# A change to a kernel

A Trainium2 kernel in raw Bass. Each change is traced through the code before it is run; then its result is given, and at the end why.

## The inputs

From the reference program:

~~~python
kernel_name = 'mk_vit_tower_cls_d1_tok_img768_r4_e47f2f'
~~~

The reference program's inputs, by name, type and shape:

~~~text
x: float32 [8, 3, 64, 64]
cls_tok: float32 [1, 1, 192]
L0_tok_W0: float32 [64, 48]
L0_tok_b0: float32 [64]
L0_tok_W1: float32 [64, 192]
L0_tok_b1: float32 [64]
L0_tok_W2: float32 [64, 768]
L0_tok_b2: float32 [64]
L0_tok_Wf: float32 [192, 192]
L0_tok_bf: float32 [192]
L0_tok_idx0: int32 [4096]
L0_tok_idx1: int32 [1024]
L0_tok_idx2: int32 [256]
L0_attn_A_real: float32 [192, 64]
L0_attn_A_imag: float32 [192, 64]
L0_attn_B_mat: float32 [192, 64]
L0_attn_C_mat: float32 [192, 64]
L0_attn_log_delta: float32 [192]
L0_ffn_w_fc: float32 [192, 6144]
L0_ffn_w_proj: float32 [6144, 192]
L0_ffn_w_gate: float32 [192, 8]
~~~

## The kernel

This version passes the check below. Parts that the changes do not touch are left out, as marked.

~~~python
import numpy as np
from contextlib import ExitStack
import concourse.bass as bass
from concourse import mybir
F32 = mybir.dt.float32
BF16 = mybir.dt.bfloat16
F16 = mybir.dt.float16
I32 = mybir.dt.int32
U32 = mybir.dt.uint32
ALU = mybir.AluOpType
ACT = mybir.ActivationFunctionType
AX = mybir.AxisListType
P = 128
B, CH, IMG = 8, 3, 64
D = 192
EMB = 64
GP = 16
NT = 256
L = NT + 1
D2 = D - P
NS = 64
TA, TB = 32, 8
CG = P // TA
NG = D // CG
XP = 8
F0 = 48
ROW0, ROW2 = 64, 64 + F0
assert ROW2 + 16 == P
NF = 256
NFFT = 2 * NF
KT = 4
H, NE = 768, 8
HT = H // P
TILES = 2 * B + 1
ROWS = B * L
NBLK = (2 * ROWS + NE * (P - 1)) // P
XW = D + NE
WC = 1024
N_FC, N_PJ = NE * H, NE * HT * D
# ... lines 40 to 46 stand in the diff
    return [n for n in (first, first + 1) if n < UNITS]
assert D * N_FC // P == N_PJ == BOUND_PIECES * WC
EPS = 1e-5
MAGIC = 1.5 * 2.0 ** 23
TWO_PI = 6.2831845
LOWEST = -3.0e38
assert NBLK == 40 and NBLK % 8 == 0
HALF_ROWS = 1024
assert ROWS - HALF_ROWS < 2048
XS_RING, O_RING = 5, 6
_WIDTHS = [("ident", P), ("ltri", P), ("iota_s", P), ("iota_b", NBLK), ("off", 6), ("ids", 2 * TILES),
           ("valid", TILES), ("ew", NE), ("eidx", NE), ("sgn", B * TA), ("cmask", CG), ("regroup", P), ("row0", B), ("half0", B), ("ones", B), ("strips", B), ("row_no", 2), ("steps", TB), ("lead", 2)]
COL = {}
_at = 0
for _name, _w in _WIDTHS:
    COL[_name] = (_at, _at + _w)
    _at += _w
NCONST = _at
def shape_constants():
    c = np.zeros((P, NCONST), np.float32)
    def put(name, a):
        c[:, COL[name][0]:COL[name][1]] = a
    p = np.arange(P)
    put("ident", np.eye(P))
    put("ltri", p[:, None] < p[None, :])
    put("iota_s", p[None, :])
    put("iota_b", np.arange(NBLK)[None, :])
    low = (p < NS)[:, None]
    put("off", np.where(low, [[0.25, 0.25, 0.5, 0.25, 0.0, 0.25]], [[0.0, 0.5, 0.75, 0.25, 0.0, 0.0]]))
    rows = np.zeros((P, TILES), np.int64)
# ... lines 77 to 130 left out
def bc(ap, axis, n):
    v = ap.unsqueeze(axis)
    shape = list(v.shape)
    shape[axis] = n
    return v.broadcast_to(shape)
def vit_layer(nc, t, out):
    with ExitStack() as ctx:
# ... lines 138 to 161 left out
        hroom = sb("hroom", [P, 2 * B * D])
# ... lines 163 to 193 left out
        blk_units = sb("blk_units", [P, NBLK], I32)
# ... lines 195 to 271 left out
        ohs = ohs_f.bitcast(F16).rearrange("p (n s k) -> p n s k", n=2, k=TILES)
# ... lines 273 to 277 left out
        iota16 = iota_f.bitcast(F16).rearrange("p (s k) -> p s k", k=TILES)
# ... lines 279 to 282 left out
        xs = xs_f.rearrange("p (k w) -> p k w", w=XW)
# ... lines 284 to 320 left out
        TILE_ORDER = [8 * lt + b for c in range(B // 2) for lt in range(2) for b in (2 * c, 2 * c + 1)] + [2 * B]
# ... lines 322 to 335 left out
        piece_high, piece_low = sem("piece_high"), sem("piece_low")
        xhigh_ready, xlow_ready = sem("xhigh_ready"), sem("xlow_ready")
# ... lines 338 to 362 left out
        y_ps, h2_ready, x_ready = sem("y_ps"), sem("h2_ready"), sem("x_ready")
        ylast_ps, h2last_ready, xlast_ready = sem("ylast_ps"), sem("h2last_ready"), sem("xlast_ready")
# ... lines 365 to 370 left out
        oh_ready, rank_ps, pick_ready, slot_ps = (sem("oh_ready"), sem("rank_ps"),
                                                              sem("pick_ready"), sem("slot_ps"))
        expert_ready, idx_ready = sem("expert_ready"), sem("idx_ready")
        base_out, x_out = sem("base_out"), sem("x_out")
        xs_clear, start_ready = sem("xs_clear"), sem("start_ready")
# ... lines 376 to 401 left out
        def _(sp):
            sp.dma_start(id1[:, :], t["id1"]).then_inc(id1_in, 16)
            sp.dma_start(id0[:, :], t["id0"]).then_inc(id0_in, 16)
            for n, name in enumerate(("a_real", "a_imag", "b_mat", "c_mat")):
# ... lines 406 to 423 left out
            for rows in (slice(0, ROW0), slice(ROW2, P)):
# ... lines 425 to 430 left out
            for n in range(8, 2 * BOUND_PIECES):
                bound_load(n)
            sp.wait_ge(raw0_in[1], 16 * GP)
            sp.dma_start(fwd[:, :, :], t["fwd"]).then_inc(four_in, 16)
            sp.dma_start(inv[:, :, :], t["inv"]).then_inc(four_in, 16)
            sp.wait_ge(gate_zero, 2)
            sp.dma_start(wga[:, 0:NE], t["w_gate"][0:P, :]).then_inc(four_in, 16)
            sp.dma_start(wgb[:, 0:NE], t["w_gate"][P:D, :]).then_inc(four_in, 16)
            def unit_loads_of(e, kinds=range(3)):
                at = e * H
                for n in [3 * e + kind for kind in kinds]:
                    before = [m for m in range(e) if UNIT_ROOM[m] == UNIT_ROOM[e]]
                    if before:
                        sp.wait_ge(piece_low, 3 * before[-1] + n % 3 + 1)
                    if n % 3 == 0:
                        sp.dma_start(unit_buffer(n), t["w_fc"][0:P, at:at + H]).then_inc(unit_in(n), 16)
                    elif n % 3 == 1:
                        for k in range(2):
                            sp.dma_start(unit_buffer(n)[D2 * k:D2 * k + D2], t["w_fc"][P:D, at:at + H]).then_inc(unit_in(n), 16)
                    else:
                        sp.dma_start(unit_buffer(n), t["w_proj"][:, e * HT * D:(e + 1) * HT * D]).then_inc(unit_in(n), 16)
            sp.wait_ge(bound_taken, 2 * BOUND_PIECES)
            sp.wait_ge(h_sb, 9)
            unit_loads_of(0)
            unit_loads_of(1)
            sp.wait_ge(uhat_ps, B)
            unit_loads_of(2)
            sp.wait_ge(h2_ready, B)
            sp.wait_ge(h2last_ready, 1)
# ... lines 460 to 476 stand in the diff
                sp.wait_ge(row_in[i % O_RING], 16 * (i // O_RING + 1))
                sp.sem_inc(landed, 1)
        @block.gpsimd
        def _(pool):
            nc.gpsimd.memset(y2t[:, :, :], 0.0).then_inc(edge_zero, 1)
            nc.gpsimd.memset(mhalf[:, :], -0.5).then_inc(edge_zero, 1)
            nc.gpsimd.memset(wga[:, :], 0.0).then_inc(gate_zero, 1)
            nc.gpsimd.memset(wgb[:, :], 0.0).then_inc(gate_zero, 1)
            pool.wait_ge(id1_in, 16)
            for g in range(8):
                nc.gpsimd.indirect_dma_start(raw1[:, g, :], None, t["px1"], bass.IndirectOffsetOnAxis(
                    ap=id1[:, g:g + 1].bitcast(U32), axis=0)).then_inc(raw1_in, 16)
            pool.wait_ge(id0_in, 16)
            for half in range(2):
                for g in range(GP):
                    nc.gpsimd.indirect_dma_start(
                        raw0[:, half, g * B * 3:(g + 1) * B * 3], None, t["px0"], bass.IndirectOffsetOnAxis(
                            ap=id0[:, half * GP + g:half * GP + g + 1].bitcast(U32), axis=0)).then_inc(raw0_in[half], 16)
            def root(n):
                pool.wait_ge(veps_ready, n + 1)
                nc.gpsimd.tensor_tensor(root_tiles(rstd, n), root_tiles(veps, n), root_tiles(mhalf, n),
                                        ALU.pow).then_inc(rstd_ready, 1)
            pool.wait_ge(edge_zero, 3)
            for n in range(6):
                root(n)
            def x_low(k):
                pool.wait_ge(xhigh_ready, k + 1)
                whole, parts = x_tiles(k)
                nc.gpsimd.tensor_tensor(parts[..., D:D + D2], whole[..., P:D], parts[..., P:D], ALU.subtract)
                nc.gpsimd.tensor_tensor(parts[..., D + D2:D + D2 + P], whole[..., 0:P], parts[..., 0:P],
                                        ALU.subtract).then_inc(xlow_ready, 1)
            root(6)
            for k in range(B // 2):
                root(7 + k)
                x_low(k)
            x_low(B // 2)
            def gather(i):
                r = i % XS_RING
                nc.gpsimd.indirect_dma_start(xs[:, r, :], None, x_rows, bass.IndirectOffsetOnAxis(
                    ap=idx[:, i:i + 1].bitcast(U32), axis=0), bounds_check=ROWS - 1,
                    oob_is_err=False).then_inc(xs_in[r], 16)
            def scatter(i):
                pool.wait_ge(landed, pool.value_load(blk_si[0:1, i:i + 1], min_val=1, max_val=NBLK + 1))
                pool.sem_inc(turn_taken, 1)
                pool.wait_ge(o_ready, i + 1)
# ... lines 522 to 527 stand in the diff
            for i in range(XS_RING):
                gather(i)
            pool.wait_ge(start_ready, 1)
            for i in range(NBLK):
                scatter(i)
                if i + XS_RING < NBLK:
                    pool.wait_ge(gate_seen, 2 * i + 2)
                    gather(i + XS_RING)
            pool.wait_ge(landed, NBLK + 1)
        @block.scalar
        def _(act):
            act.dma_start(ssm[:, 4, :], t["log_delta"].partition_broadcast(P)).then_inc(logd_in, 16)
            act.dma_start(cst[:, :], t["consts"]).then_inc(const_in, 16)
            act.dma_start(id2[:, :], t["id2"].rearrange("p q -> (p q)").partition_broadcast(P)).then_inc(id2_in, 16)
            act.dma_start(px2[:, :, :], t["px2"].rearrange("(k p) n -> p k n", p=P)).then_inc(px2_in, 16)
            act.wait_ge(abs_ready, 1)
            nc.scalar.activation(sm[:, 1], sm[:, 0], ACT.Exp, scale=-1.0).then_inc(e_ready, 1)
            act.wait_ge(w_ready, 1)
            nc.scalar.activation(sm[:, 3], sm[:, 2], ACT.Ln).then_inc(ln_ready, 1)
            act.wait_ge(rate_ready, 1)
            nc.scalar.activation(sm[:, 8], rate, ACT.Exp)
            nc.scalar.activation(sm[:, 12], rate, ACT.Exp, scale=float(NT)).then_inc(env1_ready, 1)
            for b in range(TB):
                ins = nc.scalar.activation(ye[:, :, b], rate, ACT.Exp, scale=float(b))
            ins.then_inc(yenv_ready, 1)
            def xenvelopes():
                for a in range(TA):
                    ins = nc.scalar.activation(xtab[:, a], rate, ACT.Exp, scale=float(TB * a))
                    if a % XP == XP - 1:
                        ins.then_inc(xenv_ready, 1)
# ... lines 558 to 608 left out
            def fused(half):
# ... lines 610 to 614 left out
                if half == 0:
                    act.wait_ge(h_copied, B // 2)
                    nc.scalar.activation(h[0:1, 0], bc(cls_row[:, :], 1, B), ACT.Copy).then_inc(h_sb, 4)
# ... lines 618 to 648 left out
            def high_parts(*units):
                for n in units:
                    act.wait_ge(unit_in(n), unit_loads(n))
                    high, _, scale = unit_parts(n)
                    nc.scalar.activation(high, unit_buffer(n), ACT.Copy, scale=scale).then_inc(piece_high, 1)
            def first_norm(c):
                act.wait_ge(nmr_ready, c)
                for lt in range(2):
                    for b in (2 * c, 2 * c + 1):
                        j = 8 * lt + b
                        ins = nc.scalar.activation(u[:, lt, b], h[:, lt, b], ACT.Identity, scale=rstd[:, j:j + 1],
                                                   bias=nmr[:, j:j + 1])
                ins.then_inc(u_ready, 1)
            def second_norm(c):
                act.wait_ge(norm_ready, c + 1)
                if c >= 2:
                    act.wait_ge(xlow_ready, c - 1)
                for lt in range(2):
                    for m in range(2):
                        j = 8 * lt + 2 * c + m
                        nc.scalar.activation(xp[:, c % 2, 2 * lt + m, :], h[:, lt, 2 * c + m], ACT.Identity,
                                             scale=rstd[:, j:j + 1], bias=nmr[:, j:j + 1]).then_inc(x_ready, 1)
                x_high(c)
            def x_high(k):
                if k < B // 2:
                    act.wait_ge(x_ready, 4 * k + 4)
# ... lines 675 to 688 left out
            act.wait_ge(u00_ps, 1)
            nc.scalar.activation(k0u[:, 1], ps[0:B, 5, 0:D], ACT.Copy).then_inc(u00_ready, 1)
            first_norm(2)
            act.wait_ge(h_ps, B + 1)
            nc.scalar.activation(h_last[:, :], ps[0:B, 7, LAST_AT:LAST_AT + D], ACT.Copy).then_inc(h_sb, 1)
            first_norm(3)
            act.wait_ge(scale_ready, 1)
            high_parts(0, 1, 2)
            second_norm(0)
            x_turned(0)
            second_norm(1)
            strips(0)
            high_parts(3, 4, 5)
            second_norm(2)
            x_turned(1)
            strips(1)
            act.wait_ge(parts_ps, 1)
            nc.scalar.activation(last_parts, ps[:, 2, 0:D], ACT.Copy).then_inc(parts_sb, 1)
            x_turned(2)
            second_norm(3)
            strips(2)
            x_turned(3)
            act.wait_ge(xt_ps, B // 2 + 1)
            nc.scalar.activation(xt_last[:, 0], ps[:, 2, 0:B], ACT.Copy)
            nc.scalar.activation(xt_last[0:D2, 1], ps[0:D2, 3, 0:B], ACT.Copy).then_inc(xt_sb, 1)
            x_high(B // 2)
            strips(3)
            act.wait_ge(xlow_ready, B // 2)
            nc.scalar.activation(iota16, bc(C["iota_s"], 2, TILES), ACT.Copy).then_inc(iota_ready, 1)
# ... lines 718 to 724 stand in the diff
                                     ACT.Gelu_apprx_tanh, scale=fc_back).then_inc(hs_ready, 1)
                high_parts(*units_beside(i)[0:1])
                act.wait_ge(ht_ps, i + 1)
                nc.scalar.activation(hh[:, par].rearrange("p (k n) -> p k n", k=2), ps[:, 2:4, 0:H // 2], ACT.Copy, scale=h_scale).then_inc(hh_ready, 1)
                high_parts(*units_beside(i)[1:2])
            for i in range(NBLK):
                gelu(i, i % 2)
        @block.vector
        def _(dve):
            own = Chain(dve, vec_own)
            v = nc.vector
            AR, AI, BM, CM, LD = (ssm[:, n] for n in range(5))
            v.memset(tok[ROW0:ROW2, :, 0:1], 0.0).then_inc(edge_zero, 1)
            dve.wait_ge(logd_in, 16)
            v.scalar_tensor_tensor(out=sm[:, 0], in0=LD, scalar=-1.0, in1=LD, op0=ALU.mult,
                                   op1=ALU.max).then_inc(abs_ready, 1)
            dve.wait_ge(e_ready, 1)
            v.tensor_scalar(sm[:, 2], sm[:, 1], 1.0, None, ALU.add).then_inc(w_ready, 1)
            dve.wait_ge(w_ready, 1)
            own.inc(v.scalar_tensor_tensor(out=sm[:, 4], in0=sm[:, 2], scalar=-1.0, in1=sm[:, 1], op0=ALU.add,
                                           op1=ALU.subtract))
            own.link(v.reciprocal(sm[:, 5], sm[:, 2]))
            own.link(v.tensor_tensor(sm[:, 4], sm[:, 4], sm[:, 5], ALU.mult))
            dve.wait_ge(ln_ready, 1)
            own.link(v.scalar_tensor_tensor(out=sm[:, 5], in0=LD, scalar=0.0, in1=sm[:, 3], op0=ALU.max, op1=ALU.add))
            own.link(v.tensor_tensor(delta, sm[:, 5], sm[:, 4], ALU.subtract))
            dve.wait_ge(rates_in, 16 * 4)
            v.tensor_tensor(rate, AR, delta, ALU.mult)
            v.scalar_tensor_tensor(out=turn, in0=AI, scalar=1.0 / (2.0 * np.pi), in1=delta, op0=ALU.mult,
                                   op1=ALU.mult).then_inc(rate_ready, 1)
# ... lines 755 to 773 left out
            own.inc(v.tensor_scalar(pick2[:, 0], scr_f[:, 0:2 * P], C["row_no"][:, 0:1], None, ALU.is_equal))
            v.tensor_scalar(pick2[:, 1], scr_f[:, 0:2 * P], C["row_no"][:, 1:2], None, ALU.is_equal).then_inc(pick2_ready, 1)
            own.sync()
            for k, steps in enumerate((1, 1, NT)):
# ... lines 778 to 781 left out
            own.link(v.tensor_tensor(y_turns, bc(turn, 2, TB), bc(C["steps"], 1, D), ALU.mult))
# ... lines 783 to 798 left out
            first_cols, last_cols = slice(0, CG * FIRST_GROUPS), slice(CG * FIRST_GROUPS, D)
# ... lines 800 to 807 left out
            for n, (x, y) in enumerate(((sm[:, 1], AR), (sm[:, 2], AI), (sm[:, 2], AR), (sm[:, 1], AI))):
# ... lines 809 to 816 left out
            for k in range(2):
                own.inc(v.tensor_tensor(ytab[:, k], ytab[:, k], bc(sm[:, 3 + k], 2, TB), ALU.mult))
# ... lines 819 to 838 left out
            v.tensor_tensor(zt[ROW0:P].rearrange("p (g b) d -> p g b d", b=2),
                            ps[ROW0:P, 0:4, 0:2 * D].rearrange("p g (b d) -> p g b d", b=2),
                            bc(bc(z_shared[ROW0:P, :], 1, 2), 1, 4), ALU.add).then_inc(z_sb, 1)
# ... lines 842 to 893 left out
            def low_parts(*units):
                for n in units:
                    dve.wait_ge(piece_high, n + 1)
                    high, low, scale = unit_parts(n)
                    v.scalar_tensor_tensor(out=low, in0=unit_buffer(n), scalar=scale, in1=high, op0=ALU.mult,
                                           op1=ALU.subtract).then_inc(piece_low, 1)
            def traces():
                dve.wait_ge(bound_taken, 2 * BOUND_PIECES)
                diag = rt[:, :, :, :].rearrange("p a k e -> p (a k e)")[:, 0:2 * P].rearrange("p (w n) -> p w n", w=2)
                own.link(v.tensor_tensor(diag, ps[:, 7, 0:2 * P].rearrange("p (w n) -> p w n", w=2), bc(ident, 1, 2), ALU.mult))
                v.tensor_reduce(squares[:, :], diag, AX.X, ALU.add).then_inc(trace_ready, 1)
                own.inc(v.tensor_copy(ident16[:, :], ident))
                own.inc(v.tensor_copy(ltri16[:, :], C["ltri"]))
                own.inc(v.memset(ones16[:, :], 1.0))
                own.inc(v.memset(ohb16[:, TILES], 0.0))
            def scales():
                dve.wait_ge(squares_ps, 1)
                v.tensor_copy(wsc[:, 0:2], ps[:, 7, 2 * P:2 * P + 2]).then_inc(squares_sb, 1)
                dve.wait_ge(squares_sb, 1)
                own.link(v.tensor_scalar(wsc_i[:, 0:2], wsc_i[:, 0:2], 23, None, ALU.arith_shift_right))
                own.link(v.tensor_scalar(wsc_i[:, 0:2], wsc_i[:, 0:2], 129, None, ALU.add))
                own.link(v.tensor_scalar(wsc_i[:, 0:2], wsc_i[:, 0:2], 1, None, ALU.arith_shift_right))
                own.link(v.tensor_scalar(wsc_i[:, 0:2], wsc_i[:, 0:2], 77, 198, ALU.max, ALU.min))
                own.inc(v.tensor_scalar(wsc_i[:, 2:4], wsc_i[:, 0:2], -1, 268, ALU.mult, ALU.add))
                own.inc(v.tensor_scalar(wsc_i[:, 4:5], wsc_i[:, 0:1], -14, None, ALU.add))
                own.inc(v.tensor_scalar(wsc_i[:, 5:6], wsc_i[:, 0:1], -1, 265, ALU.mult, ALU.add))
                own.inc(v.tensor_tensor(wsc_i[:, 6:7], wsc_i[:, 0:1], wsc_i[:, 1:2], ALU.add))
                own.sync()
                own.link(v.tensor_scalar(wsc_i[:, 6:7], wsc_i[:, 6:7], -152, None, ALU.add))
                v.tensor_scalar(wsc_i[:, 9:14], wsc_i[:, 2:7], 23, None, ALU.arith_shift_left).then_inc(scale_ready, 1)
            def products(c, f):
                n = 2 * c + f
                dve.wait_ge(uhat_ps, n + 1)
                re, im = (ps[:, 2 * f + k, 0:2 * D].rearrange("p (b d) -> p b d", b=2) for k in range(2))
                kr, ki = (bc(khat[:, 2 * k + f], 1, 2) for k in range(2))
                yr, yi = (yhat[:, 2 * k + f, 2 * c:2 * c + 2, :] for k in range(2))
                own.inc(v.tensor_tensor(yr, re, kr, ALU.mult))
                own.inc(v.tensor_tensor(cross[:, f, 0], im, ki, ALU.mult))
                own.inc(v.tensor_tensor(yi, re, ki, ALU.mult))
                v.tensor_tensor(cross[:, f, 1], im, kr, ALU.mult).then_inc(prod_ready, 1)
                own.sync()
# ... lines 935 to 942 stand in the diff
                dve.wait_ge(h2_ready, 2 * c + 2)
                for lt in range(2):
                    for b in (2 * c, 2 * c + 1):
                        own.inc(v.bn_stats(stats[:, 8 * lt + b], h[:, lt, b]))
                own.sync()
                for lt in range(2):
                    for b in (2 * c, 2 * c + 1):
                        own.inc(v.bn_aggr(mv[:, 8 * lt + b], stats[:, 8 * lt + b]))
                own.sync()
                return root(("both", c))
            def pair_logits(c):
                dve.wait_ge(logit_ps, c + 1)
                v.tensor_copy(lg[:, 0:2 * B].rearrange("p (l b) e -> p l b e", l=2)[:, :, 2 * c:2 * c + 2, :],
                              ps[:, x_bank(c) + 1, 0:P].rearrange("p (l b e) -> p l b e", l=2, b=2)[..., 0:NE]).then_inc(lg_ready, 1)
            def last_positions():
                dve.wait_ge(ylast_ps, 1)
                own.link(v.tensor_tensor(h_last[:, :], h_last[:, :], ps[0:B, 3, 0:D], ALU.add))
                own.link(v.tensor_tensor(k0u[:, 0], k0u[:, 0], k0u[:, 1], ALU.add))
                v.tensor_tensor(h_last[:, :], h_last[:, :], k0u[:, 0], ALU.add).then_inc(h2last_ready, 1)
                dve.wait_ge(h2last_ready, 1)
                own.link(v.bn_stats(stats[0:B, 16], h_last[:, :]))
                own.link(v.bn_aggr(mv[0:B, 16], stats[0:B, 16]))
                n = root("last")
                dve.wait_ge(rstd_ready, n + 1)
                norm(16, B, h_last[:, :], x_last[:, :]).then_inc(xlast_ready, 1)
            first_norm(0, first_stats(0))
            n1 = first_stats(1)
            n2 = first_stats(2)
            mean_times_root(1, n1, nmr_ready)
            traces()
            dve.wait_ge(khat_ready, 1)
            products(0, 0)
            mean_times_root(2, n2, nmr_ready)
            n3 = first_stats(3)
            products(0, 1)
            scales()
            mean_times_root(3, n3, nmr_ready)
            products(1, 0)
            products(1, 1)
            first_norm_last()
            n0 = second_stats(0)
            low_parts(0, 1, 2)
            products(2, 0)
            mean_times_root(0, n0, norm_ready)
            products(2, 1)
            n1 = second_stats(1)
            products(3, 0)
            mean_times_root(1, n1, norm_ready)
            products(3, 1)
# ... lines 992 to 1005 stand in the diff
            own.inc(v.tensor_copy(lg[0:B, 2 * B], ps[0:B, 2, P:P + NE]))
            pair_logits(3)
            dve.wait_ge(lg_ready, B // 2)
            own.sync()
            ew = bc(C["ew"], 1, TILES)
            def pick(src, top, oh):
                own.link(v.tensor_reduce(top, src, AX.X, ALU.max))
                own.link(v.tensor_tensor(rt[:, 0], src, bc(top, 2, NE), ALU.is_equal))
                own.link(v.tensor_tensor(rt[:, 0], rt[:, 0], ew, ALU.mult))
                own.link(v.tensor_reduce(rs[:, 3], rt[:, 0], AX.X, ALU.max))
                own.link(v.tensor_tensor(oh, ew, bc(rs[:, 3], 2, NE), ALU.is_equal))
            pick(lg[:, :, :], rs[:, 0], oh1[:, :, :])
            own.link(v.scalar_tensor_tensor(out=rt[:, 1], in0=oh1[:, :, :], scalar=LOWEST, in1=lg[:, :, :],
                                            op0=ALU.mult, op1=ALU.add))
            pick(rt[:, 1], rs[:, 1], oh2[:, :, :])
            v.tensor_tensor(rs[:, 4], rs[:, 1], rs[:, 0], ALU.subtract).then_inc(gap_ready, 1)
            own.link(v.tensor_tensor(rt[:, 0], oh1[:, :, :], oh2[:, :, :], ALU.add))
            v.tensor_tensor(ohb16[:, 0:TILES], rt[:, 0], bc(C["valid"], 2, NE), ALU.mult).then_inc(oh_ready, 1)
            dve.wait_ge(gexp_ready, 1)
            own.link(v.tensor_scalar(rs[:, 6], rs[:, 5], 1.0, None, ALU.add))
            own.link(v.reciprocal(rs[:, 7], rs[:, 6]))
            own.link(v.tensor_scalar(rs[:, 7], rs[:, 7], out_back, None, ALU.mult))
            own.link(v.tensor_tensor(rs[:, 8], rs[:, 5], rs[:, 7], ALU.mult))
            own.inc(v.tensor_tensor(rt[:, 1], oh1[:, :, :], bc(rs[:, 7], 2, NE), ALU.mult))
            own.link(v.tensor_tensor(rt[:, 2], oh2[:, :, :], bc(rs[:, 8], 2, NE), ALU.mult))
            v.tensor_tensor(xr[:, :, D:XW], rt[:, 1], rt[:, 2], ALU.add).then_inc(gates_ready, 1)
            dve.wait_ge(rank_ps, 1)
            rank = ps[:, 7, 0:(TILES + 1) * NE].rearrange("p (k e) -> p k e", e=NE)
            own.link(v.tensor_scalar(cnt_i[:, :], rank[:, TILES], 1.0, float(P - 1), ALU.max, ALU.add))
            own.link(v.tensor_scalar(cnt_i[:, :], cnt_i[:, :], 7, None, ALU.arith_shift_right))
            own.inc(v.memset(cnt[:, 0], 1.0))
            own.link(v.tensor_copy(cnt[:, 1], cnt_i[:, :]))
            own.link(v.tensor_tensor_scan(cnt[:, 2], cnt[:, 0], cnt[:, 1], 0.0, ALU.mult, ALU.add))
            own.link(v.tensor_tensor(cnt[:, 3], cnt[:, 2], cnt[:, 1], ALU.subtract))
            own.link(v.scalar_tensor_tensor(out=rt[:, 0], in0=bc(cnt[:, 3], 1, TILES), scalar=float(P), in1=rank[:, 0:TILES],
                                            op0=ALU.mult, op1=ALU.add))
            own.inc(v.tensor_tensor(rt[:, 1], rt[:, 0], oh1[:, :, :], ALU.mult))
            own.link(v.tensor_tensor(rt[:, 2], rt[:, 0], oh2[:, :, :], ALU.mult))
            for n in range(2):
                own.inc(v.tensor_reduce(pos[:, n], rt[:, 1 + n], AX.X, ALU.add))
            own.sync()
            pos_k = pos[:, :, :].rearrange("p k j -> p (k j)")
            own.link(v.tensor_scalar(blk_t[:, :], pos_k, 1.0 / P, -(P - 1) / (2.0 * P), ALU.mult, ALU.add))
            own.link(v.tensor_scalar(blk_f[:, :], blk_t[:, :], MAGIC, -MAGIC, ALU.add, ALU.add))
            own.link(v.scalar_tensor_tensor(out=slt_f[:, :], in0=blk_f[:, :], scalar=-float(P), in1=pos_k,
                                            op0=ALU.mult, op1=ALU.add))
            marks["blocks"] = own.n
            dve.wait_ge(iota_ready, 1)
# ... lines 1054 to 1061 stand in the diff
            own.inc(v.tensor_scalar(blk_units[:, :], blk_e[:, :], 3.0, 3.0, ALU.mult, ALU.add))
            own.sync()
            v.tensor_copy(blk_ei[:, :], blk_e[:, :]).then_inc(expert_ready, 1)
            dve.wait_ge(slot_ps, 1)
            signed = ps[:, 0, 0:NBLK]
            own.inc(v.tensor_scalar(late[:, :], signed, 0.0, float(HALF_ROWS), ALU.is_lt, ALU.mult))
            own.link(v.tensor_scalar(idx_f[:, :], signed, 0.0, -2.0, ALU.min, ALU.mult))
            own.link(v.scalar_tensor_tensor(out=idx_f[:, :], in0=late[:, :], scalar=-1.0, in1=idx_f[:, :], op0=ALU.add,
                                            op1=ALU.add))
            v.tensor_tensor(idx[:, :], signed, idx_f[:, :], ALU.add).then_inc(idx_ready, 1)
            own.inc(v.tensor_tensor(gsel_e, bc(C["eidx"], 1, NBLK), bc(blk_e[:, :], 2, NE), ALU.is_equal))
            own.link(v.tensor_tensor(ge_t, ge_t, bc(cnt[:, 2], 1, NBLK), ALU.mult))
            own.link(v.tensor_reduce(late[:, :], ge_t[:, :, 0:NE - 1], AX.X, ALU.max))
            v.tensor_scalar(blk_si[:, :], late[:, :], 1.0, None, ALU.add).then_inc(start_ready, 1)
            def turned(i, par):
                dve.wait_ge(bt_ps, i + 1)
                v.tensor_copy(x3[:, par], x3_ps).then_inc(bt_sb, 1)
            def gates(i):
                r = i % XS_RING
                v.tensor_tensor(gsel[:, i % 2], xs[:, r, D:XW], gsel_e[:, i, :], ALU.mult).then_inc(gate_seen, 1)
                dve.wait_ge(gate_seen, 2 * i + 1)
                v.tensor_reduce(gate[:, r:r + 1], gsel[:, i % 2], AX.X, ALU.add).then_inc(gate_seen, 1)
            def output(i):
                dve.wait_ge(gate_seen, 2 * i + 2)
                dve.wait_ge(pj_ps, i + 1)
                if i >= O_RING:
                    dve.wait_ge(landed, i - O_RING + 2)
                v.tensor_scalar(o_sb[:, i % O_RING], ps[:, 5 + i % 2, 0:D], gate[:, i % XS_RING:i % XS_RING + 1], None,
                                ALU.mult).then_inc(o_ready, 1)
            def hidden(i):
                par = i % 2
                dve.wait_ge(hh_ready, i + 1)
# ... lines 1094 to 1106 stand in the diff
                    turned(i + 1, (i + 1) % 2)
                    gates(i + 1)
                low_parts(*units_beside(i - 1)[1:2])
                output(i - 1)
                low_parts(*units_beside(i)[0:1])
                hidden(i)
            output(NBLK - 1)
        @block.tensor
        def _(pe):
            mm = nc.tensor.matmul
            def beside(n):
                for _ in range(n):
                    mm(ps[:, 1, 0:P], lhsT=ones16[:, :], rhs=ltri16[:, :], start=True, stop=True)
            pe.wait_ge(const_in, 16)
            pe.wait_ge(px2_in, 16)
            pe.wait_ge(pick2_ready, 1)
            for q in range(2):
                for b in range(B):
                    at = (q * B + b) * P
                    for k in range(2):
                        ins = mm(pf[0:48, at:at + P], lhsT=px2[:, k, b * 48:(b + 1) * 48], rhs=pick2[:, k].rearrange("p (s q) -> p q s", q=2)[:, q],
                                 start=k == 0, stop=k == 1)
            ins.then_inc(t2_ps, 1)
            def bounds(n):
                pe.wait_ge(bound_in[n % 4], 16 * (n // 4 + 1))
                room = BOUND_ROOMS[n % 4].bitcast(BF16).rearrange("p (n t) -> p n t", t=2)[:, :, 1]
                w = n // BOUND_PIECES
                for k in range(WC // P):
                    part = room[:, k * P:(k + 1) * P]
                    ins = mm(ps[:, 7, w * P:(w + 1) * P], lhsT=part, rhs=part, start=n % BOUND_PIECES == 0 and k == 0,
# ... lines 1137 to 1249 left out
            def turn_x(c):
                pe.wait_ge(x_ready, 4 * c + 4)
# ... lines 1252 to 1259 left out
            def logit_strips(c):
                pe.wait_ge(xt_sb, c + 1)
                for k, (w, rows) in enumerate(((wga, P), (wgb, D2))):
# ... lines 1263 to 1269 left out
            def inverse(c, *halves):
# ... lines 1271 to 1273 left out
                for lt in halves:
                    for kt in range(KT):
                        ins = mm(ps[:, y_bank(c) + lt, 0:2 * D], lhsT=inv[:, kt, lt * P:(lt + 1) * P],
# ... lines 1277 to 1303 left out
            inverse(3, 1)
            turn_x(1)
            last_positions()
            logit_strips(1)
            turn_x(2)
            logits_back(1)
            pe.wait_ge(parts_sb, 1)
            mm(ps[0:B, 3, 0:D], lhsT=C["strips"], rhs=last_parts, start=True, stop=True).then_inc(ylast_ps, 1)
            logit_strips(2)
            pe.wait_ge(h2_ready, B)
            beside(18)
            turn_x(3)
            pe.wait_ge(xlast_ready, 1)
            nc.tensor.transpose(ps[:, 2, 0:B], x_last[:, 0:P], ident[0:B, 0:B])
            nc.tensor.transpose(ps[0:D2, 3, 0:B], x_last[:, P:D], ident[0:B, 0:B]).then_inc(xt_ps, 1)
            logits_back(2)
            beside(10)
            logit_strips(3)
            pe.wait_ge(xt_sb, B // 2 + 1)
            mm(ps[0:B, 2, P:P + NE], lhsT=xt_last[:, 0], rhs=wga[:, 0:NE], start=True, stop=False)
            mm(ps[0:B, 2, P:P + NE], lhsT=xt_last[0:D2, 1], rhs=wgb[:, 0:NE], start=False, stop=True).then_inc(last_logit_ps, 1)
            logits_back(3)
            pe.wait_ge(oh_ready, 1)
            mm(ps[:, 7, 0:(TILES + 1) * NE], lhsT=ltri16[:, :], rhs=ohb16[:, :, :].rearrange("p k e -> p (k e)"),
               start=True, stop=False)
            for j in range(TILES):
                n = TILES - j
                ins = mm(ps[:, 7, (j + 1) * NE:(TILES + 1) * NE], lhsT=ones16[:, :], rhs=bc(ohb16[:, j], 1, n),
                         start=False, stop=j == TILES - 1)
            ins.then_inc(rank_ps, 1)
# ... lines 1334 to 1341 stand in the diff
            beside(50)
            def turn_rows(i):
                r = i % XS_RING
                pe.wait_ge(xs_in[r], 16 * (i // XS_RING + 1))
                for k in range(3):
                    ins = nc.tensor.transpose(x3_ps[:, k * P:(k + 1) * P], xs16[:, r, k * P:(k + 1) * P], ident16[:, :])
                ins.then_inc(bt_ps, 1)
            def up(i, e, par):
                pe.wait_ge(bt_sb, i + 1)
                for half in range(2):
                    for n, (x, w) in enumerate(((0, 0), (2, 0), (0, 1), (1, 2), (1, 3))):
                        ins = mm(ps[:, half, 0:H // 2], lhsT=x3[:, par, x * P:(x + 1) * P],
                                 rhs=fc16[:, bass.ds(e * H + (w * N_FC + half * (H // 2)), H // 2)],
                                 start=n == 0, stop=n == 4)
                ins.then_inc(fc_ps, 1)
            def down(i, e, par, first):
                pe.wait_ge(hh_ready, i + 1)
                if not first:
                    pe.wait_ge(o_ready, i - 1)
                for k in range(HT):
                    mm(ps[:, 5 + par, 0:D], lhsT=hh[:, par, k * P:(k + 1) * P],
                       rhs=pj16[:, bass.ds(e * HT * D + (N_PJ + k * D), D)], start=k == 0, stop=False)
                pe.wait_ge(hl_ready, i + 1)
                for k in range(HT):
                    for hidden in (hh, hl):
                        ins = mm(ps[:, 5 + par, 0:D], lhsT=hidden[:, par, k * P:(k + 1) * P],
                                 rhs=pj16[:, bass.ds(e * HT * D + k * D, D)], start=False,
                                 stop=k == HT - 1 and hidden is hl)
                ins.then_inc(pj_ps, 1)
            def turn_hidden(i, par):
                pe.wait_ge(hs_ready, i + 1)
                for k in range(HT):
                    ins = nc.tensor.transpose(ps[:, 2 + k // 3, (k % 3) * P:(k % 3 + 1) * P],
                                              hs[:, par, k * P:(k + 1) * P], ident)
                ins.then_inc(ht_ps, 1)
            def expert(i):
# ... lines 1378 to 1398 stand in the diff
                down(i - 1, e_before, (i - 1) % 2, i <= 2)
                turn_hidden(i, i % 2)
                e_before = e
            down(NBLK - 1, e_before, 1, False)
def kernel(**inputs):
    import concourse.bacc as bacc
    from concourse.bass_utils import run_bass_kernel_spmd
    a = {k: np.asarray(v) for k, v in inputs.items()}
    x = a["x"]
    def patches(p):
        n = IMG // p
        return x.reshape(B, CH, n, p, n, p).transpose(2, 4, 0, 3, 5, 1).reshape(n * n, B * p * p * CH)
    arrays = {
        "px0": patches(1), "px1": patches(2), "px2": patches(4),
        "id0": a["L0_tok_idx0"].reshape(2, P, GP).transpose(1, 0, 2).reshape(P, 2 * GP),
        "id1": a["L0_tok_idx1"].reshape(64, 2, 8).transpose(1, 0, 2).reshape(P, 8),
        "id2": a["L0_tok_idx2"].reshape(16, 2, 8).transpose(2, 0, 1).reshape(P, 2),
        "w0": np.concatenate([np.concatenate([a["L0_tok_W0"], np.repeat(a["L0_tok_b0"][:, None], P - ROW2, 1)], 1),
                              (np.arange(P - ROW0) >= F0)[None, :].astype(np.float32)]),
        "wf0": np.concatenate([a["L0_tok_Wf"].T[0:EMB], a["L0_tok_bf"][None, :]]),
        "w1": a["L0_tok_W1"].T.reshape(2, 96, EMB).transpose(1, 0, 2),
        "w2": a["L0_tok_W2"].T.reshape(GP, 48, EMB).transpose(1, 0, 2),
        "tb": np.stack([a["L0_tok_b1"], a["L0_tok_b2"]], 1),
        "wf": a["L0_tok_Wf"].T.reshape(3, EMB, D)[1:].transpose(1, 0, 2),
        "cls": a["cls_tok"].reshape(1, D),
        "a_real": a["L0_attn_A_real"].T, "a_imag": a["L0_attn_A_imag"].T,
        "b_mat": a["L0_attn_B_mat"].T, "c_mat": a["L0_attn_C_mat"].T,
        "log_delta": a["L0_attn_log_delta"],
        "w_gate": a["L0_ffn_w_gate"],
        "w_fc": a["L0_ffn_w_fc"].reshape(D, H, NE).transpose(0, 2, 1).reshape(D, NE * H),
# ... lines 1429 to 1438 left out
~~~

## The check

Each version is built for the chip and then run in the instruction-level simulator with its race detector on. The run must end, and the outputs must be finite and agree with the reference within bounds. A version can fail by a data race, a semaphore race, a deadlock, NaN or inf, wrong values, a read of memory that it has not written, or a refusal by the build. The simulator fills memory that was never written with NaN and refuses most reads of bytes that still belong to an earlier tile. The race detector takes semaphore waits and drains, with what follows from them, as order. Queue order serves between TensorE's matmuls and transposes, except in the row-tile case below; on another engine it does not order a compute instruction's write after an earlier compute instruction's read, whatever the distance. It also counts as data races, when nothing orders them, two engines on one PSUM bank and 32-partition quadrant, reads included; two matmuls from different row tiles of one tiling mode into one bank and quadrant; and two Pool instructions in which different Q7 cores both read or both write the same 16 partitions, the cores being counted from each operand's start partition. A wait on an engine's compute instruction covers its earlier compute instructions. Most reads of SBUF or PSUM bytes last written under another tensor's name are refused, padding included.

## Change 1, to the kernel above

~~~diff
--- before.py
+++ after.py
@@ -40,7 +40,9 @@
 BOUND_PIECES = D * N_FC // P // WC
 UNITS = 3 * NE
 UNIT_ROOM = [0, 0, 1, 0, 2, 1, 0, 2]
-READY_UNITS = 11
+READY_UNITS = 12
+PICKS = ((0, slice(0, 8)), (0, slice(8, TILES)), (1, slice(0, 10)), (1, slice(10, TILES)))
+PICK_STARTS = {(n, tiles.start): k + 1 for k, (n, tiles) in enumerate(PICKS)}
 FIRST_GROUPS = 36
 def units_beside(i):
     first = READY_UNITS + 2 * i
@@ -460,17 +462,17 @@
             for lt in range(2):
                 sp.dma_start(out[:, P * lt:P * lt + P, :].rearrange("b l d -> l b d"), h[:, lt]).then_inc(base_out, 16)
             sp.dma_start(out[:, NT, :], h_last[:, :]).then_inc(base_out, 16)
-            unit_loads_of(3, (0, 1))
+            unit_loads_of(3)
+            unit_loads_of(4)
             rows = x_rows.rearrange("(b l) w -> l b w", b=B)
             sp.wait_ge(gates_ready, 1)
             sp.wait_ge(xlow_ready, B // 2 + 1)
             for lt in range(2):
                 sp.dma_start(rows[P * lt:P * lt + P], xr[:, B * lt:B * lt + B, :]).then_inc(x_out, 16)
             sp.dma_start(rows[NT], xr[0:B, 2 * B, :]).then_inc(x_out, 16)
-            unit_loads_of(3, (2,))
             sp.wait_ge(base_out, 48)
             sp.sem_inc(landed, 1)
-            for e in range(4, NE):
+            for e in range(5, NE):
                 unit_loads_of(e)
             sp.wait_ge(x_out, 48)
             for i in range(NBLK):
@@ -522,6 +524,8 @@
                 nc.gpsimd.indirect_dma_start(out_rows, bass.IndirectOffsetOnAxis(
                     ap=idx[:, i:i + 1].bitcast(U32), axis=0), o_sb[:, i % O_RING, :], None, bounds_check=ROWS - 1,
                     oob_is_err=False, compute_op=ALU.add).then_inc(row_in[i % O_RING], 16)
+            pool.wait_ge(xlow_ready, B // 2 + 1)
+            nc.gpsimd.memset(xs, 0.0).then_inc(xs_clear, 1)
             pool.wait_ge(idx_ready, 1)
             pool.wait_ge(xs_clear, 1)
             pool.wait_ge(x_out, 48)
@@ -718,7 +722,7 @@
             high_parts(*range(6, 9))
             act.wait_ge(gap_ready, 1)
             nc.scalar.activation(rs[:, 5], rs[:, 4], ACT.Exp).then_inc(gexp_ready, 1)
-            high_parts(9, 10)
+            high_parts(9, 10, 11)
             def gelu(i, par):
                 act.wait_ge(fc_ps, i + 1)
                 nc.scalar.activation(hs[:, par].rearrange("p (k n) -> p k n", k=2), ps[:, 0:2, 0:H // 2],
@@ -935,8 +939,10 @@
                 v.tensor_tensor(yr, yr, cross[:, f, 0], ALU.subtract).then_inc(yhat_ready, 1)
                 dve.wait_ge(prod_ready, n + 1)
                 v.tensor_tensor(yi, yi, cross[:, f, 1], ALU.add).then_inc(yhat_ready, 1)
-            def second_stats(c):
+            def second_stats(c, *units):
                 for lt in range(2):
+                    if lt:
+                        low_parts(*units)
                     hv = h[:, lt, 2 * c:2 * c + 2, :].rearrange("p b d -> p (b d)")
                     dve.wait_ge(y_ps, 2 * c + lt + 1)
                     v.tensor_tensor(hv, hv, ps[:, y_bank(c) + lt, 0:2 * D], ALU.add).then_inc(h2_ready, 1)
@@ -992,14 +998,14 @@
             n2 = second_stats(2)
             pair_logits(0)
             mean_times_root(2, n2, norm_ready)
-            n3 = second_stats(3)
+            n3 = second_stats(3, 3)
+            low_parts(4)
             pair_logits(1)
             mean_times_root(3, n3, norm_ready)
             last_positions()
             pair_logits(2)
-            low_parts(3, 4)
+            low_parts(5)
             own.inc(v.memset(lg[:, 2 * B], 0.0))
-            v.memset(xs, 0.0).then_inc(xs_clear, 1)
             own.inc(v.tensor_copy(ids16, C["ids"]))
             own.sync()
             dve.wait_ge(last_logit_ps, 1)
@@ -1054,8 +1060,9 @@
             blk_k, slt_k, ids_k = (a.rearrange("p (n k) -> p n k", n=2) for a in (blk_f[:, :], slt_f[:, :], ids16))
             own.link(v.tensor_tensor(ohb, bc(iota16[:, 0:NBLK], 1, 2), bc(blk_k, 2, NBLK), ALU.is_equal))
             own.inc(v.tensor_tensor(mvb, ohb, bc(ids_k, 2, NBLK), ALU.mult))
-            for n in range(2):
-                v.tensor_tensor(ohs[:, n], iota16, bc(slt_k[:, n], 1, P), ALU.is_equal).then_inc(pick_ready, 1)
+            for n, tiles in PICKS:
+                v.tensor_tensor(ohs[:, n, :, tiles], iota16[:, :, tiles], bc(slt_k[:, n, tiles], 1, P),
+                                ALU.is_equal).then_inc(pick_ready, 1)
             own.link(v.tensor_tensor(ge_t, bc(C["iota_b"], 2, NE), bc(cnt[:, 2], 1, NBLK), ALU.is_ge))
             own.link(v.tensor_reduce(blk_e[:, :], ge_t, AX.X, ALU.add))
             own.link(v.tensor_scalar(blk_e[:, :], blk_e[:, :], float(NE - 1), None, ALU.min))
@@ -1094,13 +1101,14 @@
                 v.scalar_tensor_tensor(out=hl[:, par].rearrange("p (k n) -> p k n", k=2), in0=ps[:, 2:4, 0:H // 2],
                                        scalar=h_scale, in1=hh[:, par].rearrange("p (k n) -> p k n", k=2),
                                        op0=ALU.mult, op1=ALU.subtract).then_inc(hl_ready, 1)
-            low_parts(5, 6, 7)
+            low_parts(6, 7)
             turned(0, 0)
             gates(0)
-            low_parts(8, 9, 10)
+            low_parts(8, 9)
             turned(1, 1)
             gates(1)
             hidden(0)
+            low_parts(10, 11)
             low_parts(*units_beside(0)[0:1])
             for i in range(1, NBLK):
                 if i + 1 < NBLK:
@@ -1334,8 +1342,8 @@
             pe.wait_ge(vec_own, marks["blocks"])
             beside(20)
             for k in range(2 * TILES):
-                if k % TILES == 0:
-                    pe.wait_ge(pick_ready, k // TILES + 1)
+                if (k // TILES, k % TILES) in PICK_STARTS:
+                    pe.wait_ge(pick_ready, PICK_STARTS[k // TILES, k % TILES])
                 ins = mm(ps[:, 0, 0:NBLK], lhsT=ohs[:, k // TILES, :, k % TILES], rhs=mvb[:, k // TILES, :, k % TILES],
                          start=k == 0, stop=k == 2 * TILES - 1)
             ins.then_inc(slot_ps, 1)
@@ -1378,21 +1386,21 @@
                 return pe.value_load(blk_ei[0:1, i:i + 1], min_val=0, max_val=NE - 1)
             pe.wait_ge(expert_ready, 1)
             pe.wait_ge(idx_ready, 1)
-            def units_of_expert(i):
+            def units_of_expert(i, e):
                 if i < NE:
-                    pe.wait_ge(piece_low, pe.value_load(blk_units[0:1, i:i + 1], min_val=3, max_val=UNITS))
+                    pe.wait_ge(piece_low, e * 3 + 3)
                     pe.sem_inc(expert_here, 1)
                 elif i == NE:
                     pe.wait_ge(piece_low, UNITS)
-            units_of_expert(0)
             e_before = expert(0)
+            units_of_expert(0, e_before)
             turn_rows(0)
             up(0, e_before, 0)
             turn_rows(1)
             turn_hidden(0, 0)
             for i in range(1, NBLK):
-                units_of_expert(i)
                 e = expert(i)
+                units_of_expert(i, e)
                 up(i, e, i % 2)
                 if i + 1 < NBLK:
                     turn_rows(i + 1)
~~~

### Trace

1. Inventory of the diff, in order.
- READY_UNITS goes from 11 to 12. PICKS splits the slot masks four ways, with TILES = 17.
- SP: `unit_loads_of(3)` becomes whole. `unit_loads_of(4)` moves ahead of `gates_ready`, `xlow_ready` and `sp.wait_ge(base_out, 48)`. The later loop starts at 5.
- Pool gets the memset of xs, after `xlow_ready` 5. The DVE copy of it goes.
- Act: `high_parts(9, 10, 11)`.
- DVE: low parts are 3 inside `second_stats(3, 3)`, then 4, 5, then (6, 7), (8, 9), (10, 11).
- DVE and PE: `pick_ready` now counts to 4.
- PE: `units_of_expert(i, e)` waits `piece_low` at `e * 3 + 3` instead of a value loaded from blk_units.

2. PICKS. The pieces are tiles 0..7, 8..16, 0..9 and 10..16, so both halves are covered. PICK_STARTS is (0,0):1, (0,8):2, (1,0):3, (1,10):4. PE at k=8 waits 2, at k=17 waits 3, and at k=27 (1,10) waits 4. Each matmul reads one tile column k, written by the piece already counted. The operands are fp16 slices with `slt_k[:, n, tiles]` broadcast over P, giving [P, P, len] on all three. VectorE takes these shapes. This closes.

3. Are the low parts in order? The sequence is 0,1,2 | 3 | 4 | 5 | 6,7 | 8,9 | 10,11 | `units_beside(0)[0]` = 12. In the loop, trip 1 does 13 and 14, trip 2 does 15 and 16, and trip 6 does 23. The total is 24 = UNITS with no gap. Act does 0..11, then 12 and 13 in gelu(0), and so on, the same set.

4. Does PE starve? `cnt_i` is floored to at least one block per expert, so block i has e <= i. Block 0 needs 3, block 1 needs 6, and block 2 needs 9, with 10 done before hidden(0). Block 3 needs 12, reached after hidden(0), for which PE's turn_hidden(0, 0) stands ahead of block 1's `piece_low` wait. Block 4 needs 15, done in DVE trip 1 before hidden(1). Block 7 needs 24, done in trip 6 before output(5). At i == 8 the wait is UNITS, already met. No cycle appears here.

5. Do SP waits form a cycle? For e=3, room 0, before = [0, 1], so the waits are 4, 5 and 6. Value 6 is low_parts(5), after pair_logits(2). That needs `logit_ps` 3, which asks nothing of `gates_ready` or of units 9 to 11. Act's `high_parts(9, 10, 11)` needs the e=3 loads, which are therefore reachable. e=5 (room 1, before [2]) waits 7..9. e=6 (room 0, before [0, 1, 3]) waits 10..12, met after hidden(0). Act first needs unit 18 in gelu(3). e=7 (room 2, before [4]) waits 13..15, met by trip 2, and unit 21 is needed in gelu(4). No deadlock.

6. low_parts(3) sits before the `y_ps` 8 wait. It needs `piece_high` 4. Act's high_parts(3, 4, 5) follow second_norm(1) and strips(0), which do not need second_stats(3). The destination of unit 3's low half and its possible neighbours stand in omitted lines, so an overlap with the inverse transform's operands stays unjudged.

7. The xs memset on Pool. The gather waits `xs_clear` 1, which is incremented by the memset itself, so the Q7 cores are joined before the DMA. Before it, `xlow_ready` 5 covers the last x_low, and through `xhigh_ready` 5 it covers Act's late x_high(4). Earlier users of xs_f's bytes are in omitted lines. `pool.wait_ge(idx_ready, 1)` comes after, so no circle forms. GpSimd writing SBUF is legal.

8. `unit_loads_of(4)`: what guards its destination? UNIT_ROOM is [0,0,1,0,2,1,0,2]. For e=4, `before` is the m < 4 with room 2, which is empty. So `unit_loads_of` issues no wait of its own, and room 2's first tenant relied on waits around the call. Previously these were `gates_ready`, `xlow_ready` 5 and `base_out` 48. What did room 2 hold before?

9. The definition of the rooms is omitted, but `hroom = sb("hroom", [P, 2 * B * D])` is printed. Its size is 2*8*192 = 3072 fp32 per partition, exactly h's [P, 2, B, D]. An expert's three units need 768 + 768 + 1152 = 2688 fp32, which fits. A separate room under h points to reuse of h's bytes. Room 2 is the one whose first load stood behind h's output stores. hs or hh could hardly share it, since gelu carries no `base_out` order.

10. Who still reads h when e=4 loads now? Act's second_norm(3): reaching `piece_low` 6 passes through `logit_ps` 3, and PE's `logits_back(2)` follows `turn_x(3)`, which waits `x_ready` 16. Those reads are covered. DVE's bn_stats and adds precede low_parts(5) through own.sync. The remaining readers are the two DMAs `sp.dma_start(out[...], h[:, lt]).then_inc(base_out, 16)`.

11. Are those ordered before the unit 12 to 14 loads? Both are issued from SP, but the DMA page of the Trainium skill says same-queue issue orders no two DMAs; only the full completion semaphore does. `sp.wait_ge(base_out, 48)` now comes after `unit_loads_of(4)`. Between them stand only waits on `piece_low`, which no DVE step derives from `base_out`. Hence the read of h and the write of room 2 are unordered. In time the stores probably finish first, so values might stay right, but the race detector takes waits only.

12. Weighing. Picks, unit counts, PE thresholds and the Pool memset hold on the printed lines. The early e=4 load without `base_out` is the leading fault, conditional on room 2 lying in hroom, which the size and the old placement make likely. The forecast is a data race between the base output stores reading h and the expert 4 weight loads.

Verdict before the run: it fails with a data race (chance of passing: 24 in 100).

### Result

The version failed with a data race.

~~~text
RaceCondition: Single-core race (core 0)
WRITE(hroom) without proper synchronization with prior op READ(hroom) that updates base_out to 16, but this WRITE only waited on base_out >= 0. Both are SDMA packets (numbered per (queue, engine) ring, over the whole run, in the order their producers registered them): prior is packets on HWDGE queue of SP (qSPDynamicHW) engines 0,1,2,3,4,5,6,7,8,9,10,11,12,13,14,15 (#55 on engine 0); current is packets on HWDGE queue of SP (qSPDynamicHW) engines 0,1,2,3,4,5,6,7,8,9,10,11,12,13,14,15 (#63 on engine 0): the two DMAs spray these bytes over their engines differently (or the simulator does not know [cut]
Prior Instruction I-131 :  SP DMACopy wait:S[h2last_ready]>=1 out=[dt.float32@out_set:[[192, 128], [49344, 8], [1, 192]]] in=[dt.float32@hroom_set:[[3072, 128], [192, 8], [1, 192]]] queue=qSPDynamicHW mode=Copy oob_is_err=True cce_op=AluOpType.bypass single_packet=False ant_dge_precooked=True  update:S[base_out]+=16
Current Instruction I-142 :  SP DMACopy out=[dt.float32@hroom_set+768:[[3072, 64], [1, 768]]] in=[dt.float32@w_fc_set+789504:[[6144, 64], [1, 768]]] queue=qSPDynamicHW mode=Copy oob_is_err=True cce_op=AluOpType.bypass single_packet=False ant_dge_precooked=False  update:S[units_in7]+=16
~~~

## Trying a fix

Steps 8 to 11 found it: the READ is the `h[:, 0]` store, `base_out` its semaphore. The WRITE at hroom+768 is unit 13; source offset 789504 = 128*6144 + 4*768. Its 64 partitions spray differently from the store's 128, so the ring gives no order.

~~~diff
--- before.py
+++ after.py
@@ -464,4 +464,5 @@
             sp.dma_start(out[:, NT, :], h_last[:, :]).then_inc(base_out, 16)
             unit_loads_of(3)
+            sp.wait_ge(base_out, 48)
             unit_loads_of(4)
             rows = x_rows.rearrange("(b l) w -> l b w", b=B)
@@ -471,5 +472,4 @@
                 sp.dma_start(rows[P * lt:P * lt + P], xr[:, B * lt:B * lt + B, :]).then_inc(x_out, 16)
             sp.dma_start(rows[NT], xr[0:B, 2 * B, :]).then_inc(x_out, 16)
-            sp.wait_ge(base_out, 48)
             sp.sem_inc(landed, 1)
             for e in range(5, NE):
~~~

The count 48 covers all three base stores before any expert 4 load, and `landed` still follows it on SP. The stores are already issued and need nothing later, so no cycle arises; expert 4 stays ahead of `gates_ready`. What remains is a hidden fault in omitted layouts: the bytes of xs before the Pool memset, or the destination of unit 11's earlier high part. The repair itself looks sound. Chance of passing: 73 in 100.

The patched version passed the check.

The pass confirms that `sp.wait_ge(base_out, 48)` ahead of `unit_loads_of(4)` cures the race, in the simulator and not on a chip. Expert 4's loads still precede `gates_ready`, but give up their overlap with the base stores, and the x row stores now also queue behind that wait. The forecast's worries about xs bytes and unit 11 rested on left-out lines; the check found no fault there.

## Why change 1 failed

Within one queue of one DMA engine, a later packet's write comes after an earlier packet's read. Nothing orders packets on different engines, so where the reading DMA and the overwriting DMA put the same bytes on different engines, the overwrite needs an order from outside the ring, such as a wait for the reader's full completion count. Before the change, `sp.wait_ge(base_out, 48)` stood ahead of the expert 4 loads and gave that order.

The DMA page of the Trainium skill says that nothing orders DMAs across the 16 engines, so a chip could overwrite h before it is stored; the other work in between makes that improbable in time.

The trace in hindsight. Steps 8 to 11 decided it: empty `before`, h's size, the store still reading.

Step 11 is false in "same-queue issue orders no two DMAs". On one queue of one engine, a later packet's write comes after an earlier packet's read. The race rests on the different spray. The step's closing clause, that the detector "takes waits only", is false too: the message numbers packets per ring and gives the differing spray as a reason why ring order does not serve here.

Step 9 guessed that room 2 lies in hroom, since the room definitions are left out; the message confirms it. Step 10 places the `logit_ps` increment in the left-out body of `logits_back`; the patched version adds no wait for Act's reads of h and passes, so the order that the step claims is there.

Step 6's doubt about unit 3's low half and step 7's about earlier users of xs bytes are settled for the checker by the patched version, which keeps both. It also keeps the four slot masks of step 2. The counts 4, 5, 6, then 7..9, 10..12 and 13..15, and unit 23 in trip 6, recount correctly.

To carry over. When a load into reused SBUF is moved ahead of a semaphore wait, list every DMA still reading those bytes and find the completion wait that covers each, or show that every byte's read and later write fall in one ring; one issuing queue does not order two DMAs whose partition counts spray them over engines differently.
